# A change to a kernel

A Trainium2 kernel in raw Bass. Each change is traced through the code before it is run; then its result is given, and at the end why.

## The inputs

The reference program's inputs, by name, type and shape:

~~~text
x: float32 [8, 256, 512]
ctx_512: float32 [8, 256, 128]
L0_attn_w_in: float32 [2048, 512]
L0_attn_w_out: float32 [512, 1024]
L0_attn_conv_w: float32 [1024, 1, 4]
L0_attn_conv_b: float32 [1024]
L0_attn_D: float32 [1024]
L0_xattn_Wq: float32 [512, 512]
L0_xattn_Wkv_expand: float32 [1024, 128]
L0_xattn_Wout: float32 [512, 512]
L0_ffn_W_router: float32 [512, 8]
L0_ffn_We_gate: float32 [8, 512, 352]
L0_ffn_We_up: float32 [8, 512, 352]
L0_ffn_We_down: float32 [8, 352, 512]
L0_ffn_Ws_gate: float32 [512, 704]
L0_ffn_Ws_up: float32 [512, 704]
L0_ffn_Ws_down: float32 [704, 512]
~~~

## The kernel

This version passes the check below. Parts that the changes do not touch are left out, as marked.

~~~python
from contextlib import ExitStack
import concourse.bass as bass
from concourse import mybir
F32 = mybir.dt.float32
F32R = mybir.dt.float32r
BF16 = mybir.dt.bfloat16
I32 = mybir.dt.int32
U32 = mybir.dt.uint32
ALU = mybir.AluOpType
ACT = mybir.ActivationFunctionType
AX_X = mybir.AxisListType.X
P = 128
B, S, D = 8, 256, 512
T = B * S
GT = 512
GROUPS = T // GT
GB = GT // S
# ... lines 18 to 65 left out
        def sem(name):
            return ctx.enter_context(nc.semaphore(name))
# ... lines 68 to 423 left out
        self.q_hi, self.q_lo, self.o_hi, self.o_lo, self.kv_hi, self.kv_lo = (
            w.rearrange("p (c n) -> p c n", n=D) for w in at)
        self.units = [(w_kv, at[4], at[5]),
                      (w_q[0], at[0][:, 0:h], at[1][:, 0:h]), (w_q[1], at[0][:, h:n], at[1][:, h:n]),
                      (w_o[0], at[2][:, 0:h], at[3][:, 0:h]), (w_o[1], at[2][:, h:n], at[3][:, h:n])]
def cross_attention(nc, x1_dram, ctx_t, weights, x2_dram, left_ln, ident, xt, c_raw, res, ln, spare, c_hi, c_lo, split_dram,
                    rounded, own_a, own_b, shared):
    with ExitStack() as ctx:
        def sb(name, shape, dt=F32):
            return ctx.enter_context(nc.sbuf_tensor("b_" + name, shape, dt))
        def sem(name):
            return ctx.enter_context(nc.semaphore("b_" + name))
        def pair(name):
            return [sem(name + "_even"), sem(name + "_odd")]
        wq_hi, wq_lo, wkv_hi, wkv_lo = weights.q_hi, weights.q_lo, weights.kv_hi, weights.kv_lo
        wo_hi, wo_lo = weights.o_hi, weights.o_lo
        UH = HEADS // 2
        UC = DC // 2
        BT = S // P
        K_ROWS = 3 * HD
        M_ROWS = K_ROWS + 2
        LAST = GROUPS - 1
        KH, KL, QH, QL = range(4)
        mask = sb("mask", [P, 3 * P])
        pick = sb("pick", [P, HC, HD])
        spread = sb("spread", [P, HC, P], F32R)
        x_hi = sb("x_hi", [P, DC, S], F32R)
        x_lo = sb("x_lo", [P, DC, S], F32R)
        split = spare[:, 0:16 * S].rearrange("p (u s c t) -> p u s c t", u=2, s=4, c=UC)
        a_hi = spare[:, 16 * S:20 * S].rearrange("p (c t) -> p c t", c=DC)
        a_lo = spare[:, 20 * S:24 * S].rearrange("p (c t) -> p c t", c=DC)
        sk, sq = ((r[:, 0:2 * UH * S].rearrange("p (u i t) -> p u i t", u=2, i=UH),
                   sb(name, [P, 2, UH, S], F32R)[:]) for name, r in (("sk", rounded[1]), ("sq", rounded[0])))
        v = sb("v", [P, 2, BT, D])
        dump = sb("dump", [P, 2, 3 * P])
        peak = sb("peak", [P, 2, BT, UH])
        m_split = sb("m_split", [HD + UH, 2, S], F32R)
        m_hi, m_lo = m_split[0:UH], m_split[HD:HD + UH]
        pt = sb("pt", [P, HEADS, 3 * P])
        rinv = own_a[:, 2 * UH * S:2 * UH * S + S]
        r_hi = sb("r_hi", [P, S], F32R)
        r_lo = sb("r_lo", [P, S], F32R)
        a_raw = sb("a_raw", [P, DC, S])
        left_bias = sb("left_bias", [P, TILES])
        bln = Moments(sb, "x2", BT)
        ps_pj = ctx.enter_context(nc.psum_tensor("b_ps_pj", [P, 2, 512], F32))
        ps_s = ctx.enter_context(nc.psum_tensor("b_ps_s", [P, 2, 512], F32))
        ps_x = ctx.enter_context(nc.psum_tensor("b_ps_x", [P, 2, 512], F32))
        ps_o = ctx.enter_context(nc.psum_tensor("b_ps_o", [P, 2, 512], F32))
        consts = sem("consts")
        inputs_loaded = pair("inputs_loaded")
        res_loaded = sem("res_loaded")
        c_hi_done = sem("c_hi_done")
        c_lo_done = sem("c_lo_done")
        xkq_ready = sem("xkq_ready")
        xkq_hi_done = sem("xkq_hi_done")
        xkq_lo_done = sem("xkq_lo_done")
        split_stored = sem("split_stored")
        stack_loaded = pair("stack_loaded")
        v_ready = sem("v_ready")
        v_done = sem("v_done")
        s_ready = sem("s_ready")
        max_done = sem("max_done")
        m_ready = sem("m_ready")
        m_hi_done = sem("m_hi_done")
        m_lo_done = sem("m_lo_done")
        m_loaded = sem("m_loaded")
        e_ready = sem("e_ready")
        exp_done = sem("exp_done")
        cut_done = sem("cut_done")
        sums_o_ready = sem("sums_o_ready")
        rinv_lo_done = sem("rinv_lo_done")
        r_hi_o_kept = sem("r_hi_o_kept")
        spread_ready = sem("spread_ready")
        a_raw_done = sem("a_raw_done")
        a_hi_done = sem("a_hi_done")
        a_lo_done = sem("a_lo_done")
        out_ready = sem("out_ready")
        out_added = sem("out_added")
        ln_step = sem("ln_step")
        var_done = sem("var_done")
        rstd_done = sem("rstd_done")
        normed_done = sem("normed_done")
        normed_stored = sem("normed_stored")
        FIRST_T, END_T = -1, B + 1
        NORMED = B - GB
        spread_from = a_raw[:, 0:2].rearrange("p a t -> p (a t)").rearrange("p (c h m) -> p c h m", c=HC, h=HC)
        def real(b):
            return 0 <= b < B
        def half(tile, b):
            return tile[:, BT * (b % GB):BT * (b % GB) + BT]
# ... lines 515 to 521 stand in the diff
            return 6 * (b - GB) + 3 + 2 * u
        def q_count(b, u):
            return 6 * (b - GB) + 4 + 2 * u
        def split_count(b, u):
            return 32 * (2 * (b - GB) + u + 1)
        def sums_count(b):
            return 3 * b + 1
        def o_count(b, u):
            return 3 * b + 2 + u
        def inverse_count(b):
            return 2 * b + 1
        def inverse_lo_count(b):
            return 2 * b + 2
        def r_hi_count(b):
            return 1 + 3 * b + 1
        def o_kept_count(b, u):
            return 1 + 3 * b + 2 + u
        def order(b, u, i):
            return HEADS * b + UH * u + i
        block = ctx.enter_context(nc.Block())
        @block.sync
        def _(sp):
            def store_k(b, u):
                sp.wait_ge(xkq_lo_done, k_count(b, u))
                sp.wait_ge(stack_loaded[u], 96 * (b - 2))
                sp.dma_start(split_dram[b % 2, u, KH:KL + 1].rearrange("s p n -> p s n").bitcast(F32),
                             split[:, u, KH:KL + 1].rearrange("p s c t -> p s (c t)").bitcast(F32))\
                    .then_inc(split_stored, 16)
            def store_q(b, u):
                sp.wait_ge(xkq_lo_done, q_count(b, u))
                sp.dma_start(split_dram[b % 2, u, QH:QL + 1].rearrange("s p n -> p s n").bitcast(F32),
                             split[:, u, QH:QL + 1].rearrange("p s c t -> p s (c t)").bitcast(F32))\
                    .then_inc(split_stored, 16)
            def load_stack(b, u):
                if b >= GB:
                    sp.wait_ge(split_stored, split_count(b, max(u, int(b == GB))))
                    sp.wait_ge(e_ready, order(b - 2, u, UH - 1) + 1)
                for into, parts in ((sk, (KH, KL, KH)), (sq, (QL, QH, QH))):
                    for r, s in enumerate(parts):
                        sp.dma_start(into[b % 2][r * HD:(r + 1) * HD, u].rearrange("p (c h) t -> p c h t", c=UC).bitcast(F32),
                                     split_dram[b % 2, u, s].rearrange("(h r) (c t) -> r c h t", h=HC, c=UC).bitcast(F32))\
                            .then_inc(stack_loaded[u], 16)
            def load_peaks(b, u):
                sp.wait_ge(m_lo_done, 2 * b + u + 1)
                for r, m in ((K_ROWS, m_hi), (K_ROWS + 1, m_lo)):
                    sp.dma_start(sq[b % 2][r:r + 1, u].bitcast(F32), m[:, u].bitcast(F32)).then_inc(m_loaded, 16)
            def load_inputs(b):
                sp.wait_ge(xkq_ready, x_count(b - 2, 1))
                if b // GB == LAST:
                    sp.wait_ge(normed_stored, 16)
                sp.dma_start(half(xt, b), rows_of(x1_dram, b)).then_inc(inputs_loaded[b % 2], 16)
                sp.wait_ge(c_lo_done, b - 2 - GB + 1)
                sp.dma_start(c_raw[:, (b % 2) * S:(b % 2 + 1) * S],
                             ctx_t[b // GB][:, (b % 2) * S:(b % 2 + 1) * S]).then_inc(inputs_loaded[b % 2], 16)
            def load_res(b):
                if b >= GB:
                    sp.wait_ge(normed_stored, 16 + 16 * (b - 1))
                    sp.wait_ge(out_added, 2 * (b - 1))
                sp.dma_start(half(res, b), rows_of(x1_dram, b)).then_inc(res_loaded, 16)
            for u in range(2):
                load_stack(1, u)
            for t in range(FIRST_T, END_T):
                b = projected(t)
                if t == B - 1:
                    sp.wait_ge(e_ready, order(B - 2, 1, UH - 1) + 1)
                    shared.load_part(sp, 0)
                    shared.load_part(sp, 1)
                    sp.wait_ge(xkq_ready, x_count(B - 1, 1))
                    sp.wait_ge(normed_stored, 16 + 16 * (t - 2))
                    sp.dma_start(xt[:], x2_dram[0]).then_inc(inputs_loaded[0], 16)
                    sp.dma_start(own_b[:, 0:4 * GT].rearrange("p (t d) -> p t d", t=TILES), x2_dram[1])\
                        .then_inc(inputs_loaded[0], 16)
                if 0 <= t - 2 < NORMED:
                    sp.wait_ge(normed_done, TILES + BT * (t - 2) + BT)
                    sp.dma_start(rows_of(x2_dram, t - 2), half(res, t - 2)).then_inc(normed_stored, 16)
                if t == 1:
                    sp.wait_ge(normed_stored, 16)
                    load_res(0)
                    load_res(1)
                if real(t):
                    load_peaks(t, 1)
                if real(b + 2):
                    load_inputs(b + 2)
                if t < 0:
                    load_peaks(0, 0)
                if real(b):
                    store_k(b, 0)
                    store_q(b, 0)
                if real(t + 2) and t >= 0:
                    load_stack(t + 2, 0)
                if real(b):
                    store_k(b, 1)
                if t >= 0 and real(t + 1):
                    load_peaks(t + 1, 0)
                if real(b):
                    store_q(b, 1)
                if 2 <= t < B:
# ... lines 619 to 622 left out
                if real(t + 2) and t >= 0:
# ... lines 624 to 630 left out
        def _(pool):
# ... lines 632 to 639 left out
                pool.affine_select(out=diagonal, in_=diagonal, compare_op=ALU.is_ge, fill=0.0, base=0,
                                   pattern=[[0, 2], [1, P]], channel_multiplier=-1).then_inc(cut_done, 1)
            def rest(b, u):
                pool.wait_ge(a_hi_done, 2 * b + u + 1)
                cs = slice(UC * u, UC * u + UC)
                pool.tensor_tensor(a_lo[:, cs], a_raw[:, cs], a_hi[:, cs].bitcast(F32), ALU.subtract).then_inc(a_lo_done, 1)
            pool.memset(mask[:], 0.0).then_inc(consts, 1)
            pool.wait_ge(consts, 1)
            for c in (0, 2):
                pool.affine_select(out=mask[:, c * P:(c + 1) * P], in_=mask[:, c * P:(c + 1) * P], compare_op=ALU.is_ge,
                                   fill=MASKED, base=0, pattern=[[-1, P]], channel_multiplier=1).then_inc(consts, 1)
            context(GB)
            pool.memset(ln.power[:], -0.5).then_inc(consts, 1)
            pool.memset(bln.power[:], -0.5).then_inc(consts, 1)
            pool.memset(pick[:], 0.0).then_inc(consts, 1)
            pool.memset(a_raw[:, 0:2], 0.0).then_inc(consts, 1)
            pool.wait_ge(consts, 7)
            for c in range(HC):
                pool.memset(pick[:, c, c:HD:HC], 1.0).then_inc(consts, 1)
            pool.affine_select(out=spread_from, in_=spread_from, compare_op=ALU.not_equal, fill=1.0, base=0,
                               pattern=[[-1, HC], [-HD, HC], [0, HD]], channel_multiplier=1).then_inc(consts, 1)
            pool.wait_ge(consts, 12)
            for k in sk:
                pool.memset(k[K_ROWS:M_ROWS].bitcast(F32), 1.0).then_inc(consts, 1)
            pool.wait_ge(consts, 14)
            for t in range(0, B):
                if real(projected(t)):
                    context(projected(t))
                for u in range(2):
                    for i in range(UH):
                        cut(t, u, i)
                        if t == 0 and u == 0 and i == 7:
                            pool.wait_ge(var_done, 1)
                            pool.tensor_tensor(left_ln.rstd[:], left_ln.var[:], left_ln.power[:], ALU.pow)\
                                .then_inc(rstd_done, 1)
                        if t and u == 0 and i in (3, 4):
                            rest(t - 1, i - 3)
                if 0 <= t - 1 < NORMED:
                    pool.wait_ge(var_done, 1 + t)
                    pool.tensor_tensor(bln.rstd[:], bln.var[:], bln.power[:], ALU.pow).then_inc(rstd_done, 1)
        @block.scalar
        def _(act):
            act.preload_act_table_set("exp_and_others")
            def context(b):
                if b >= 2 * GB:
                    act.wait_ge(inputs_loaded[b % 2], 32 * (b // 2 - 1))
                act.wait_ge(v_ready, 2 * (b - 2) + 2)
                act.activation(c_hi[:, b % 2], c_raw[:, (b % 2) * S:(b % 2 + 1) * S], ACT.Copy).then_inc(c_hi_done, 1)
            def turned(b, u):
                act.wait_ge(xkq_ready, x_count(b, u))
                if b > GB:
                    act.wait_ge(xkq_ready, q_count(b - 1, 1))
                act.activation(x_hi[:, UC * u:UC * u + UC].rearrange("p c t -> p (c t)"), ps_pj[:, u], ACT.Copy)\
                    .then_inc(xkq_hi_done, 1)
            def keys(b, u):
                act.wait_ge(xkq_ready, k_count(b, u))
                if b > GB:
                    act.wait_ge(split_stored, split_count(b - 1, u))
                act.activation(split[:, u, KH].rearrange("p c t -> p (c t)"), ps_pj[:, u], ACT.Copy).then_inc(xkq_hi_done, 1)
            def queries(b, u):
                act.wait_ge(xkq_ready, q_count(b, u))
                act.activation(split[:, u, QH].rearrange("p c t -> p (c t)"), ps_pj[:, 1], ACT.Copy).then_inc(xkq_hi_done, 1)
            def peaks(b, u):
                act.wait_ge(m_ready, 2 * b + u + 1)
                if b:
                    act.wait_ge(m_loaded, 32 * (2 * (b - 1) + u + 1))
                act.activation(m_hi[:, u], ps_o[0:UH, 1 - u, 0:S], ACT.Copy).then_inc(m_hi_done, 1)
            def values(b, k):
                act.wait_ge(v_ready, 2 * b + k + 1)
                if b >= 2:
                    act.wait_ge(sums_o_ready, o_count(b - 2, 1))
                act.activation(v[:, b % 2, k], ps_pj[:, k], ACT.Copy).then_inc(v_done, 1)
            def exponent(b, u, i):
                act.wait_ge(e_ready, order(b, u, i) + 1)
                if b and u == 0 and i == 0:
                    act.wait_ge(sums_o_ready, o_count(b - 1, 1))
                act.activation(pt[:, UH * u + i], ps_x[:, i % 2, 0:3 * P], ACT.Exp, scale=SCALE).then_inc(exp_done, 1)
# ... lines 717 to 743 stand in the diff
                    act.wait_ge(spread_ready, 2 * b)
                act.activation(r_hi[:], rinv[:], ACT.Copy).then_inc(r_hi_o_kept, 1)
                for u in range(2):
                    act.wait_ge(sums_o_ready, o_count(b, u))
                    if b:
                        act.wait_ge(a_lo_done, 2 * (b - 1) + u + 1)
                    act.activation(a_raw[:, UC * u:UC * u + UC].rearrange("p c t -> p (c t)"), ps_o[:, u], ACT.Copy)\
                        .then_inc(r_hi_o_kept, 1)
            def attended(b, u):
                act.wait_ge(a_raw_done, 2 * b + u + 1)
                if b:
                    act.wait_ge(out_ready, 2 * b)
                cs = slice(UC * u, UC * u + UC)
                act.activation(a_hi[:, cs], a_raw[:, cs], ACT.Copy).then_inc(a_hi_done, 1)
            values(0, 0)
            values(0, 1)
            context(GB)
            turned(GB, 0)
            turned(GB, 1)
            keys(GB, 0)
            queries(GB, 0)
            peaks(0, 0)
            keys(GB, 1)
            queries(GB, 1)
            act.wait_ge(consts, 12)
            act.activation(spread[:], spread_from.rearrange("p c h m -> p c (h m)"), ACT.Copy).then_inc(r_hi_o_kept, 1)
            for t in range(B):
                for u in range(2):
                    for i in range(UH):
                        exponent(t, u, i)
                        fill(t, u, i)
                        if i == 4 and u == 0:
                            peaks(t, 1)
                        if i == 1 and u == 1 and real(t + 1):
                            peaks(t + 1, 0)
                        if t >= 1 and u == 0 and i in (2, 3):
                            attended(t - 1, i - 2)
                        if t == B - 1 and (u, i) in ((0, 6), (1, 1)):
                            shared.round_part(act, u)
                        if t == 0 and u == 1 and 3 <= i < 3 + TILES:
                            if i == 3:
                                act.wait_ge(ln_step, TILES + 7)
                            k = i - 3
                            act.activation(res[:, k], res[:, k], ACT.Identity, scale=left_ln.rstd[:, k:k + 1],
                                           bias=left_bias[:, k:k + 1]).then_inc(normed_done, 1)
                if t == B - 1:
                    shared.round_part(act, 2)
                keep(t)
            for u in range(2):
                attended(B - 1, u)
        @block.vector
        def _(dve):
            def turned(b, u):
                dve.wait_ge(xkq_hi_done, x_count(b, u))
                cs = slice(UC * u, UC * u + UC)
                dve.tensor_tensor(x_lo[:, cs].rearrange("p c t -> p (c t)"), ps_pj[:, u],
                                  x_hi[:, cs].rearrange("p c t -> p (c t)").bitcast(F32), ALU.subtract).then_inc(xkq_lo_done, 1)
            def keys(b, u):
                dve.wait_ge(xkq_hi_done, k_count(b, u))
                dve.tensor_tensor(split[:, u, KL].rearrange("p c t -> p (c t)"), ps_pj[:, u],
                                  split[:, u, KH].rearrange("p c t -> p (c t)").bitcast(F32), ALU.subtract)\
                    .then_inc(xkq_lo_done, 1)
            def queries(b, u):
                dve.wait_ge(xkq_hi_done, q_count(b, u))
                dve.tensor_tensor(split[:, u, QL].rearrange("p c t -> p (c t)"), ps_pj[:, 1],
                                  split[:, u, QH].rearrange("p c t -> p (c t)").bitcast(F32), ALU.subtract)\
                    .then_inc(xkq_lo_done, 1)
            def peaks(b, u):
                dve.wait_ge(m_hi_done, 2 * b + u + 1)
                dve.tensor_tensor(m_lo[:, u], ps_o[0:UH, 1 - u, 0:S], m_hi[:, u].bitcast(F32), ALU.subtract)\
                    .then_inc(m_lo_done, 1)
            def maxima(b, u, i):
                n = order(b, u, i)
                if n >= 2:
                    dve.wait_ge(max_done, n - 1)
                dve.wait_ge(s_ready, n + 1)
                for k, cols in ((0, slice(0, P)), (1, slice(P, 3 * P))):
                    ins = dve.tensor_tensor_reduce(dump[:, n % 2, cols], ps_s[:, n % 2, cols], mask[:, cols],
                                                   -1.0, 3e38, ALU.add, ALU.min, peak[:, u, k, i:i + 1])
                ins.then_inc(max_done, 1)
            def add(b, k):
                if k == 0:
                    dve.wait_ge(res_loaded, 16 * max(b + 1, GB))
                dve.wait_ge(out_ready, 2 * b + k + 1)
                r = half(res, b)[:, k]
                dve.tensor_tensor(r, ps_pj[:, 0], r, ALU.add).then_inc(out_added, 1)
            def norm_step(b, k):
                if 0 <= b < NORMED:
                    if k < BT:
                        dve.wait_ge(out_added, 2 * b + k + 1)
                    moments_step(dve, half(res, b), bln, k, ln_step, TILES + 7 + (BT + 6) * b, var_done)
            def normed(b, k):
                dve.wait_ge(rstd_done, 1 + b + 1)
                r = half(res, b)[:, k]
                dve.tensor_scalar(r, r, bln.mean[:, k:k + 1], bln.rstd[:, k:k + 1], ALU.subtract, ALU.mult)\
                    .then_inc(normed_done, 1)
            def invert(b):
                dve.wait_ge(sums_o_ready, sums_count(b))
                dve.reciprocal(rinv, ps_x[:, 0, 0:S]).then_inc(rinv_lo_done, 1)
                dve.wait_ge(r_hi_o_kept, r_hi_count(b))
                dve.tensor_tensor(r_lo[:], rinv[:], r_hi[:].bitcast(F32), ALU.subtract).then_inc(rinv_lo_done, 1)
            def normalize(b, u):
                dve.wait_ge(spread_ready, 2 * b + u + 1)
                a = a_raw[:, UC * u:UC * u + UC].rearrange("p c t -> p (c t)")
                dve.tensor_tensor(a, ps_o[:, u], a, ALU.mult).then_inc(a_raw_done, 1)
            def fill(t, u, i):
                b, o = projected(t), t - 1
                if u == 0:
# ... lines 852 to 862 stand in the diff
                        if t == B - 1:
# ... lines 864 to 872 stand in the diff
                            norm_step(o, 0)
                        if i == 3:
                            add(o, 1)
                            if t == B - 1:
                                shared.rest_part(dve, 1)
                        if i >= 4:
                            norm_step(o, i - 3)
            dve.wait_ge(consts, 3)
            for i in range(UH):
                maxima(0, 0, i)
                if i == 2:
                    turned(GB, 0)
                    turned(GB, 1)
                if i == 3:
                    keys(GB, 0)
            for i in range(UH):
                maxima(0, 1, i)
                if i == 0:
                    queries(GB, 0)
                if i == 1:
                    peaks(0, 0)
                    keys(GB, 1)
                if i == 5:
                    queries(GB, 1)
            for t in range(B):
                for u in range(2):
                    for i in range(UH):
                        if real(t + 1):
                            maxima(t + 1, u, i)
                        fill(t, u, i)
                        if t >= 1 and u == 0 and i in (1, 2):
                            normalize(t - 1, i - 1)
                        if u == 0 and i == 5:
                            peaks(t, 1)
                        if u == 1 and i == 2 and real(t + 1):
                            peaks(t + 1, 0)
                        if t == 0 and u == 0 and i < TILES + 3:
                            moments_step(dve, res, left_ln, i, ln_step, 0, var_done)
                        if t == 0 and u == 1 and i == 2:
                            dve.wait_ge(rstd_done, 1)
                            dve.scalar_tensor_tensor(left_bias[:], left_ln.mean[:], -1.0, left_ln.rstd[:], ALU.mult,
                                                     ALU.mult).then_inc(ln_step, 1)
                invert(t)
            for u in range(2):
                normalize(B - 1, u)
            for u in range(2):
                dve.wait_ge(a_hi_done, 2 * (B - 1) + u + 1)
                cs = slice(UC * u, UC * u + UC)
                dve.tensor_tensor(a_lo[:, cs], a_raw[:, cs], a_hi[:, cs].bitcast(F32), ALU.subtract).then_inc(a_lo_done, 1)
            shared.rest_part(dve, 2)
            for k in range(BT):
                dve.bn_stats(ln.stats[:, k], res[:, k])
            for k in range(BT):
                add(B - 1, k)
                dve.wait_ge(out_added, 2 * (B - 1) + k + 1)
                dve.bn_stats(ln.stats[:, BT + k], res[:, BT + k])
        @block.tensor
        def _(pe):
            def turn(b, u):
                pe.wait_ge(v_done, 2 * (b - 2) + u + 1)
                if u == 0 and b >= 2 * GB:
                    pe.wait_ge(inputs_loaded[b % 2], 32 * (b // 2 - 1))
                for c in range(UC):
                    for k in range(BT):
                        mm = pe.transpose(ps_pj[:, u, c * S + k * P:c * S + (k + 1) * P],
                                          half(xt, b)[:, k, (UC * u + c) * P:(UC * u + c + 1) * P], ident[:])
                mm.then_inc(xkq_ready, 1)
            def keys(b, u):
                if u == 0:
                    pe.wait_ge(c_lo_done, b - GB + 1)
                    pe.wait_ge(xkq_lo_done, x_count(b, 0))
                else:
                    pe.wait_ge(xkq_lo_done, q_count(b, 0))
                for c in range(UC):
                    cols = slice((UC * u + c) * P, (UC * u + c + 1) * P)
                    mm = three_pass(pe, ps_pj[:, u, c * S:(c + 1) * S], wkv_hi[:, 0, cols], wkv_lo[:, 0, cols],
                                    c_hi[:, b % 2], c_lo[:, b % 2], True, True)
                mm.then_inc(xkq_ready, 1)
            def query(b, c):
                if c == 0:
                    pe.wait_ge(xkq_lo_done, x_count(b, 1))
                if c == UC:
                    pe.wait_ge(xkq_lo_done, k_count(b, 1))
                cols = slice(c * P, (c + 1) * P)
                for j in range(DC):
                    mm = three_pass(pe, ps_pj[:, 1, c % UC * S:(c % UC + 1) * S], wq_hi[:, j, cols], wq_lo[:, j, cols],
                                    x_hi[:, j], x_lo[:, j], j == 0, j == DC - 1)
                if c % UC == UC - 1:
# ... lines 961 to 976 stand in the diff
            def out(b, k, part):
                t = b + 1
                pe.wait_ge(a_lo_done, 2 * b + part + 1)
# ... lines 980 to 989 stand in the diff
                for c in range(UC * part, UC * part + UC):
                    mm = three_pass(pe, ps_pj[:, 0], a_hi[:, c, rows], a_lo[:, c, rows], wo_hi[:, c], wo_lo[:, c],
                                    c == 0, c == DC - 1)
                if part == 1:
                    mm.then_inc(out_ready, 1)
            def scores(b, u, i):
                n = order(b, u, i)
                if i == 0 and b:
                    pe.wait_ge(stack_loaded[u], 96 * b)
                if n >= 2:
                    pe.wait_ge(max_done, n - 1)
                q, k = (s[b % 2][0:K_ROWS, u, i] for s in (sq, sk))
                for r in range(BT):
                    mm = pe.matmul(ps_s[:, n % 2, r * P:(1 + 2 * r) * P], q[:, r * P:(r + 1) * P], k[:, 0:(r + 1) * P],
                                   start=True, stop=True)
                mm.then_inc(s_ready, 1)
            def peaks(b, u):
                pe.wait_ge(max_done, order(b, u, UH - 1) + 1)
                t = b if u == 1 else b - 1
                if t >= 1:
                    pe.wait_ge(a_raw_done, 2 * (t - 1) + (1 if u == 1 else 2))
                for r in range(BT):
                    mm = pe.transpose(ps_o[0:UH, 1 - u, r * P:(r + 1) * P], peak[:, u, r], ident[:])
                mm.then_inc(m_ready, 1)
            def below_peak(b, u, i):
                n = order(b, u, i)
                if i == 0:
                    pe.wait_ge(consts, 14)
                    if b and u == 0:
                        pe.wait_ge(rinv_lo_done, inverse_count(b - 1))
                    pe.wait_ge(m_loaded, 32 * (2 * b + u + 1))
                if n >= 2:
                    pe.wait_ge(exp_done, n - 1)
                q, k = (s[b % 2][0:M_ROWS, u, i] for s in (sq, sk))
                for r in range(BT):
                    mm = pe.matmul(ps_x[:, i % 2, 2 * r * P:(2 + r) * P], k[:, r * P:(r + 1) * P], q[:, r * P:S],
                                   start=True, stop=True)
                mm.then_inc(e_ready, 1)
            def attend(b):
                pe.wait_ge(exp_done, HEADS * (b + 1) - 1)
                for c in range(DC):
                    pe.wait_ge(cut_done, HEADS * b + HC * (c + 1))
                    for r in range(BT):
                        for h in range(HC):
                            mm = pe.matmul(ps_x[h * HD:(h + 1) * HD, 0, r * P:S], pick[:, c],
                                           pt[:, HC * c + h, 2 * r * P:(2 + r) * P],
                                           start=c == 0 and r == 0, stop=c == DC - 1 and r == BT - 1)
                mm.then_inc(sums_o_ready, 1)
                pe.wait_ge(v_done, 2 * b + 2)
                for c in range(DC):
                    if c == 0:
                        pe.wait_ge(m_lo_done, 2 * b + 2)
                    if c == UC and real(b + 1):
                        pe.wait_ge(m_lo_done, 2 * b + 3)
                    if c % UC == 0 and b:
                        pe.wait_ge(a_raw_done, 2 * (b - 1) + c // UC + 1)
                    for r in range(BT):
                        for h in range(HC):
                            head = HC * c + h
                            mm = pe.matmul(ps_o[h * HD:(h + 1) * HD, c // UC, c % UC * S + r * P:(c % UC + 1) * S],
                                           v[:, b % 2, r, head * HD:(head + 1) * HD], pt[:, head, 2 * r * P:(2 + r) * P],
                                           start=r == 0, stop=r == BT - 1)
                    if c % UC == UC - 1:
                        mm.then_inc(sums_o_ready, 1)
            def spread_out(b):
                pe.wait_ge(rinv_lo_done, inverse_lo_count(b))
                if b == 0:
                    pe.wait_ge(r_hi_o_kept, 1)
                for u in range(2):
                    pe.wait_ge(r_hi_o_kept, o_kept_count(b, u))
                    for c in range(UC):
                        to = ps_o[:, u, c * S:(c + 1) * S]
                        pe.matmul(to, spread[:, UC * u + c], r_lo[:], start=True, stop=False)
                        mm = pe.matmul(to, spread[:, UC * u + c], r_hi[:], start=False, stop=True)
                    mm.then_inc(spread_ready, 1)
# ... lines 1065 to 1090 stand in the diff
                    value(0, i)
                if i == 2:
                    turn(GB, 0)
                    turn(GB, 1)
                if i == 3:
                    keys(GB, 0)
                if i in (5, 7):
                    query(GB, (i - 5) // 2)
            for i in range(UH):
                scores(0, 1, i)
                if i == 0:
                    peaks(0, 0)
                    keys(GB, 1)
                if i in (2, 4):
                    query(GB, UC + (i - 2) // 2)
            for t in range(B):
                for u in range(2):
                    for i in range(UH):
                        if real(t + 1):
                            scores(t + 1, u, i)
                        below_peak(t, u, i)
                        if t >= 1 and u == 0 and i == 1:
                            spread_out(t - 1)
                        if u == 0 and i == 4:
                            peaks(t, 1)
                        if u == 1 and i == 1 and real(t + 1):
                            peaks(t + 1, 0)
                        fill(t, u, i)
                attend(t)
            spread_out(B - 1)
            for k in range(BT):
                for part in range(2):
                    out(B - 1, k, part)
E_N = 8
DE = 352
DS = 704
E_UNITS = (P, P, DE - 2 * P)
S_UNITS = DS // P + 1
HALF = DS - (S_UNITS - 1) * P
S_ROWS = [slice(0, P)] * (S_UNITS - 1) + [slice(P - HALF, P)]
SLOTS = 256
BLOCKS = SLOTS // P
PAIRS = 2 * T // SLOTS
SINGLES = E_N - 1
E_TILES = PAIRS + SINGLES
SPAN = 3
NB = BLOCKS * PAIRS + SINGLES + 1
NT = T // P
F16 = mybir.dt.float16
class Routing:
    def __init__(self, sb):
        self.token_of = sb("token_of", [P, NB], I32)
        self.slot = sb("slot", [P, 2, NT], I32)
        self.weight = sb("weight", [P, 2, NT])
        self.expert_of = sb("expert_of", [P, E_TILES + 1], I32)
# ... lines 1146 to 1285 left out
def route(nc, x2_dram, w_router, sums, ln, ident, shared, we_gate_up, we_down, raw, xg, x2_rows,
          kept, x_next, x_others, rt):
    with ExitStack() as ctx:
        def sb(name, shape, dt=F32):
            return ctx.enter_context(nc.sbuf_tensor("r_" + name, shape, dt))
        def sem(name):
            return ctx.enter_context(nc.semaphore("r_" + name))
        xt = (x_next[:], *x_others, kept)
        lg_t = x_next[0:2 * E_N].rearrange("p t d -> p (t d)")
        before = sb("before", [P, P])
# ... lines 1296 to 1365 left out
        turned = sem("turned")
# ... lines 1367 to 1461 left out
        def _(dve):
# ... lines 1463 to 1488 left out
            dve.wait_ge(turned, 1)
# ... lines 1490 to 1590 left out
        def _(pe):
# ... lines 1592 to 1616 left out
            mm.then_inc(turned, 1)
# ... lines 1618 to 1642 left out
def experts(nc, x2_rows, w_gate_up, w_down, y_dram, ident, raw, xg, x2_first, x2_next, y, spare, shared, y_stored, rt):
    with ExitStack() as ctx:
        def sb(name, shape, dt=F32):
            return ctx.enter_context(nc.sbuf_tensor("e_" + name, shape, dt))
        def sem(name):
            return ctx.enter_context(nc.semaphore("e_" + name))
# ... lines 1649 to 1952 left out
        def _(pe):
# ... lines 1954 to 1966 left out
            def wait_inputs(m, k, c):
                if small(k):
                    pe.wait_ge(x_lo_done, count(m, k, HALVES, 1) + 1)
                elif c % HC2 == 0:
# ... lines 1971 to 2053 left out
        def sem(name):
            return ctx.enter_context(nc.semaphore("c_" + name))
# ... lines 2056 to 2304 left out
def layouts(inputs):
    import numpy as np
    def get(name):
        return np.asarray(inputs["L0_" + name])
    def square(name):
        return get(name).T.reshape(2, 2, P, D).transpose(0, 2, 1, 3).reshape(2, P, 2 * D)
    def gate_up(gate, up, width):
        both = np.stack([get(gate), get(up)], axis=-2)
# ... lines 2313 to 2315 left out
    def shared_gate_up():
        gate, up = get("ffn_Ws_gate"), get("ffn_Ws_up")
# ... lines 2318 to 2321 left out
    out = {
        "x_t": x.reshape(GROUPS, GT, DC, P).transpose(0, 3, 2, 1),
        "x_tok": x.reshape(GROUPS, TILES, P, D).transpose(0, 2, 1, 3),
        "w_in": get("attn_w_in").reshape(2, JC, P, DC, P).transpose(1, 4, 3, 0, 2).reshape(JC, P, 1024),
        "w_out": get("attn_w_out").reshape(D, JC // 2, 2, P).transpose(1, 3, 2, 0).reshape(JC // 2, P, 1024),
        "conv_w": get("attn_conv_w").reshape(JC, P, TAPS).transpose(1, 0, 2),
        "conv_b": get("attn_conv_b").reshape(JC, P).T,
        "gain": get("attn_D").reshape(JC, P).T,
        "ctx_t": ctx.reshape(GROUPS, GT, L).transpose(0, 2, 1),
        "w_q": square("xattn_Wq"),
        "w_kv": get("xattn_Wkv_expand").T,
        "w_o": square("xattn_Wout"),
        "w_router": get("ffn_W_router").reshape(DC, P, E_N).transpose(1, 0, 2),
        "we_gate_up": gate_up("ffn_We_gate", "ffn_We_up", DE),
        "we_down": get("ffn_We_down"),
        "ws_gate_up": shared_gate_up(),
        "ws_down": get("ffn_Ws_down"),
    }
    return {k: np.ascontiguousarray(v) for k, v in out.items()}
def kernel(**inputs):
# ... lines 2342 to 2348 left out
    out = nc.dram_tensor("out", (B, S, D), F32, kind="ExternalOutput").ap()
# ... lines 2350 to 2352 left out
~~~

## The check

Each version is built for the chip and then run in the instruction-level simulator with its race detector on. The run must end, and the outputs must be finite and agree with the reference within bounds. A version can fail by a data race, a semaphore race, a deadlock, NaN or inf, wrong values, a read of memory that it has not written, or a refusal by the build. The simulator fills memory that was never written with NaN and refuses most reads of bytes that still belong to an earlier tile.

## Change 1, to the kernel above

~~~diff
--- before.py
+++ after.py
@@ -515,7 +515,7 @@
         def rows_of(dram, b):
             return dram[b // GB][:, BT * (b % GB):BT * (b % GB) + BT]
         def projected(t):
-            return {-1: GB, 0: B}.get(t, t + 2)
+            return t + 3
         def x_count(b, u):
             return 6 * (b - GB) + u + 1
         def k_count(b, u):
@@ -717,27 +717,24 @@
             def fill(t, u, i):
                 b = projected(t)
                 if u == 0:
+                    if real(t + 1) and i < BT:
+                        values(t + 1, i)
                     if real(b):
-                        if i == 0:
+                        if i == 1:
                             context(b)
+                        if i == 2:
                             turned(b, 0)
-                        if i == 1:
                             turned(b, 1)
-                        if i == 2:
+                        if i == 4:
                             keys(b, 0)
-                        if i == 4:
+                        if i == 6:
                             queries(b, 0)
                 else:
                     if real(b):
                         if i == 0:
                             keys(b, 1)
-                        if i == 4:
+                        if i == 5:
                             queries(b, 1)
-                    if real(t + 1):
-                        if i == 5:
-                            values(t + 1, 0)
-                        if i == 6:
-                            values(t + 1, 1)
             def keep(b):
                 act.wait_ge(rinv_lo_done, inverse_count(b))
                 if b:
@@ -852,11 +849,11 @@
                     if i < BT and 0 <= t - 2 < NORMED:
                         normed(t - 2, i)
                     if real(b):
-                        if i < 2:
-                            turned(b, i)
-                        if i == 3:
+                        if i in (2, 3):
+                            turned(b, i - 2)
+                        if i == 4:
                             keys(b, 0)
-                        if i == 5:
+                        if i == 6:
                             queries(b, 0)
                     if i == 7 and real(o):
                         add(o, 0)
@@ -864,9 +861,9 @@
                             shared.rest_part(dve, 0)
                 else:
                     if real(b):
-                        if i == 1:
+                        if i == 0:
                             keys(b, 1)
-                        if i == 5:
+                        if i == 6:
                             queries(b, 1)
                     if real(o):
                         if i == 2:
@@ -961,16 +958,13 @@
                     mm.then_inc(xkq_ready, 1)
             def value(b, k):
                 t = b - 1
-                p = projected(t)
-                if t == 0:
-                    pe.wait_ge(xkq_lo_done, q_count(GB, 1) if k else k_count(GB, 0))
-                elif t >= 1 and k == 0:
-                    pe.wait_ge(out_added, 2 * t)
-                elif t >= 1:
-                    if real(p):
-                        pe.wait_ge(xkq_lo_done, q_count(p, 1))
-                    else:
-                        pe.wait_ge(v_done, 2 * t + 2)
+                p = projected(t - 1)
+                if t >= 2 and k == 0:
+                    pe.wait_ge(out_added, 2 * (t - 1))
+                elif t >= 0 and real(p):
+                    pe.wait_ge(xkq_lo_done, q_count(p, 1) if k else k_count(p, 0))
+                elif t >= 0:
+                    pe.wait_ge(v_done, 2 * t + 2)
                 rows = slice(k * P, (k + 1) * P)
                 three_pass(pe, ps_pj[:, k], c_hi[:, b % 2, rows], c_lo[:, b % 2, rows], wkv_hi[:, 1], wkv_lo[:, 1],
                            True, True).then_inc(v_ready, 1)
@@ -980,10 +974,10 @@
                 if part == 0:
                     if k == 1:
                         pe.wait_ge(out_added, 2 * b + 1)
-                    elif real(t + 2):
-                        pe.wait_ge(xkq_lo_done, k_count(t + 2, 0))
-                    elif t < B:
-                        pe.wait_ge(v_done, 2 * t + 1)
+                    elif real(projected(t)):
+                        pe.wait_ge(xkq_lo_done, k_count(projected(t), 0))
+                    elif real(t + 1):
+                        pe.wait_ge(v_done, 2 * (t + 1) + 1)
                     else:
                         pe.wait_ge(out_added, 2 * b)
                 rows = slice(k * P, (k + 1) * P)
@@ -1065,26 +1059,27 @@
             def fill(t, u, i):
                 b, o = projected(t), t - 1
                 if u == 0:
+                    if real(t + 1) and i == 0:
+                        value(t + 1, 0)
+                        value(t + 1, 1)
                     if real(b):
-                        if i == 0:
+                        if i == 1:
                             turn(b, 0)
                             turn(b, 1)
-                        if i == 2:
+                        if i == 3:
                             keys(b, 0)
-                        if i in (3, 4):
-                            query(b, i - 3)
+                        if i in (4, 5):
+                            query(b, i - 4)
                     if real(o) and i in (5, 6):
                         out(o, 0, i - 5)
                 else:
                     if real(b):
                         if i == 0:
                             keys(b, 1)
-                        if i in (3, 4):
-                            query(b, i - 1)
+                        if i in (4, 5):
+                            query(b, i - 2)
                     if real(o) and i in (1, 2):
                         out(o, 1, i - 1)
-                    if real(t + 1) and i in (5, 6):
-                        value(t + 1, i - 5)
             for i in range(UH):
                 scores(0, 0, i)
                 if i < BT:
~~~

### Trace

1. Hunks in order.
 - `projected` becomes `t + 3`: t = -1→2, 0→3, 1→4, …, 4→7, 5→8. It was 2, none, 3, 4, …, so batch b is now projected at step b-3, not b-2. The sync, Pool, ACT, DVE and PE programs all use it.
 - ACT `fill`: `values(t + 1, ·)` moves to the start of step t, `context`/`turned`/`keys`/`queries` move later. Touches `c_hi`, `x_hi`, `split`, `v`, `ps_pj`.
 - DVE `fill` (two hunks): slots for `turned`, `keys`, `queries`.
 - PE `value`: new waits on `out_added`, `xkq_lo_done`, `v_done`, for `ps_pj` banks 0 and 1.
 - PE `out`: waits for bank 0 through `projected(t)`.
 - PE `fill`: `value` first, then `turn`, `keys`, `query` at later slots.
 The sync program is not edited, but its `b = projected(t)` moves.

2. Does `value` find its bank free? At t=0, `value(1,0)` has p = projected(-1) = 2 and waits `k_count(2,0)` = 3. `value(1,1)` waits `q_count(2,1)` = 6. DVE does both in its prologue. At t=1, k=0 waits `k_count(3,0)`; no `out` ran at t=0, since o = -1. At t=2, k=0 waits `out_added` ≥ 2, the two adds of batch 0 made in step 1; k=1 waits `q_count(4,1)`. At t=6, p = 8 is not real, so k=1 waits `v_done` ≥ 14, the evacuation of values(6). Both banks are covered.

3. `turn(3, u)` writes `ps_pj[:, u]` after `v_done` ≥ 2*1+u+1, the copies of values(1), which ACT makes at i=0 and 1 of step 0. `keys(3,0)` waits `c_lo_done` ≥ 2 and `x_count(3,0)` = 7. `query(3,0)` enters bank 1 after `x_count(3,1)` = 8, `keys(3,1)` after `q_count(3,0)`, `query(3,2)` after `k_count(3,1)`. The index `query(b, i - 2)` at i = 4, 5 gives 2 and 3, as needed.

4. `out` at t=1 waits `k_count(4,0)`, so `keys(4,0)` has left bank 0. At t=5, projected is 8, so the wait is `v_done` ≥ 2*6+1 = 13, values(6,0) made at step 5. At t=7 neither is real and `out_added` ≥ 2*6 holds the bank. No fault in these.

5. Is `c_hi[:, 1]` overwritten too early? ACT `context(3)` waits `v_ready` ≥ 2*(3-2)+2 = 4, that is both `value(1, ·)` matmul groups. It stands at i=1 of step 0, after `values(1, 1)`. That closes on the wait.

6. Can the sync queue hang at step 0? Its order is `load_peaks(0,1)` (DVE u=0, i=5), `load_inputs(5)` (`xkq_ready` ≥ 8 and `c_lo_done` ≥ 2), `store_k(3,0)` (DVE i=4), `store_q(3,0)` (i=6), `load_stack(2,0)`, `store_k(3,1)` (u=1, i=0), `load_peaks(1,0)` (u=1, i=2), `store_q(3,1)`. PE's `below_peak(0,1,0)` needs only `load_peaks(0,1)`, which is first. `load_inputs(6)` is at t=1, where `if t == 1` already waits `normed_stored` ≥ 16. Pool's `context(3)` precedes `cut(0, …)`, but ACT reaches context(3) after exponents that need no cut of step 0. No cycle appears on the printed lines.

7. Next is `split` and `split_stored`. Four stores per batch each add 16, from `store_k`/`store_q` for u = 0, 1, and `split_count(b, u)` = 32*(2*(b-2)+u+1). For b=2 the targets are 32 and 64, for b=3 they are 96 and 128. At t=-1 the queue issues `store_k(2,0)`, `store_q(2,0)`, `store_k(2,1)`, `store_q(2,1)`. `if real(t + 2) and t >= 0` is false there, so no `split_stored` wait stands among them. Up to 64 may be in flight together.

8. ACT `keys(3,0)` now runs at i=4 of step 0, behind `act.wait_ge(split_stored, split_count(b - 1, u))` = 32. It then rewrites `split[:, 0, KH]`, which `store_k(2,0)` reads. Must the 32 come from the two u=0 stores? The u=1 stores need only `xkq_lo_done` ≥ 5 and 6, which DVE gives in its prologue. The Trainium skill's DMA page says completion is not FIFO per issuing engine, and that DMAs in flight sharing one semaphore can fill each other's count. 32 can come from a mix of the u=0 and u=1 stores' increments, while `store_k(2,0)` still reads.

9. Is there another path that orders ACT behind all of batch 2's stores? In the version before, `keys(3,0)` ran in step 1. There ACT's `exponent(1,0,0)` followed PE's `scores(2,0,0)`, whose `pe.wait_ge(stack_loaded[u], 96 * b)` = 192 needs `load_stack(2,0)`. That load follows the sync wait for 64 (`max(u, int(b == GB))` makes it 64), so all four stores were known complete. In the new step 0, PE runs `scores(1, …)`, which needs only 96, from the early `load_stack(1, u)` that waits for no store. `turned(3, ·)` waits `q_count(2,1)` on `xkq_ready`, compute only. No printed wait supplies the order.

10. The sync queue itself: at t=0 `load_stack(2,0)` waits `split_stored` ≥ 64, but now after `store_k(3,0)` and `store_q(3,0)` are issued. Were those held until 64? `store_k(3,0)` waits `xkq_lo_done` ≥ `k_count(3,0)` and `stack_loaded[0]` ≥ 96; behind it is ACT's 32. `store_q(3,0)` follows `queries(3,0)`, before `keys(3,1)`, the first ACT wait for 64. So six stores, 96 in all, can be outstanding against a wait for 64. It can be met with `store_q(2,1)` unfinished, and `load_stack(2,1)`, waiting for the same 64, would then read stale `split_dram[0, 1]`.

11. A middle trip, t=1: `load_stack(3,0)` waits 96, while both u=1 stores of batch 3 and the u=0 stores of batch 4 may already be issued, in sum 160. ACT's `keys(4,0)` waits the same 96 with 128 possibly issued. Formerly `load_stack(t + 2, 0)` stood between the u=0 and the u=1 stores of that same batch, so each target equalled everything then issued. The shift by one batch undid that spacing. The DRAM parity itself is sound: `store_k(4, ·)` writes half 0 after `stack_loaded[u]` ≥ 192.

12. Weighing: bank, context and queue-order checks close; the `split_stored` counts do not. The earliest fault is ACT's wait for 32 in `keys(3,0)` with four stores outstanding; the sync wait for 64 follows. Under it lies a possible data race on `split` and `split_dram`, but the detector should first meet the wait that different increments can satisfy. The forecast is a semaphore race on `split_stored`.

Verdict before the run: it fails with a semaphore race (chance of passing: 6 in 100).

### Result

The version failed with a semaphore race.

~~~text
SemaphoreRace: Activation (I-2328) waits for semaphore $158 b_split_stored >= 32, which can be met by SP (I-1681) (incremented it to 16), SP (I-1683) (incremented it to 32) and also by SP (I-1686) (incremented it to 48), SP (I-1688) (incremented it to 64): on hardware the wait may pass after either.
~~~

## Trying a fix

Step 8 found it: Activation's wait for 32 in `keys(3, 0)` needs the `u = 0` stores, I-1681 and I-1683, but the `u = 1` stores, I-1686 and I-1688, can supply it. Step 10 shows the same for `load_stack`. One semaphore per `u` separates them all.

~~~diff
--- before.py
+++ after.py
@@ -479,5 +479,5 @@
         xkq_hi_done = sem("xkq_hi_done")
         xkq_lo_done = sem("xkq_lo_done")
-        split_stored = sem("split_stored")
+        split_stored = pair("split_stored")
         stack_loaded = pair("stack_loaded")
         v_ready = sem("v_ready")
@@ -523,6 +523,6 @@
         def q_count(b, u):
             return 6 * (b - GB) + 4 + 2 * u
-        def split_count(b, u):
-            return 32 * (2 * (b - GB) + u + 1)
+        def split_count(b):
+            return 32 * (b - GB + 1)
         def sums_count(b):
             return 3 * b + 1
@@ -547,13 +547,13 @@
                 sp.dma_start(split_dram[b % 2, u, KH:KL + 1].rearrange("s p n -> p s n").bitcast(F32),
                              split[:, u, KH:KL + 1].rearrange("p s c t -> p s (c t)").bitcast(F32))\
-                    .then_inc(split_stored, 16)
+                    .then_inc(split_stored[u], 16)
             def store_q(b, u):
                 sp.wait_ge(xkq_lo_done, q_count(b, u))
                 sp.dma_start(split_dram[b % 2, u, QH:QL + 1].rearrange("s p n -> p s n").bitcast(F32),
                              split[:, u, QH:QL + 1].rearrange("p s c t -> p s (c t)").bitcast(F32))\
-                    .then_inc(split_stored, 16)
+                    .then_inc(split_stored[u], 16)
             def load_stack(b, u):
                 if b >= GB:
-                    sp.wait_ge(split_stored, split_count(b, max(u, int(b == GB))))
+                    sp.wait_ge(split_stored[u], split_count(b))
                     sp.wait_ge(e_ready, order(b - 2, u, UH - 1) + 1)
                 for into, parts in ((sk, (KH, KL, KH)), (sq, (QL, QH, QH))):
@@ -695,5 +695,5 @@
                 act.wait_ge(xkq_ready, k_count(b, u))
                 if b > GB:
-                    act.wait_ge(split_stored, split_count(b - 1, u))
+                    act.wait_ge(split_stored[u], split_count(b - 1))
                 act.activation(split[:, u, KH].rearrange("p c t -> p (c t)"), ps_pj[:, u], ACT.Copy).then_inc(xkq_hi_done, 1)
             def queries(b, u):
~~~

Each semaphore now gets two stores per batch, so its target is 32 * (b - GB + 1). The next batch's stores on it follow `keys(b + 1, u)`, which waits for that target, so no later increment can fill a `load_stack` wait. The patch takes one more semaphore, and a left-out use of `split_stored` would break. The bank, queue and input-load orders recounted for the shifted batch close, so passing is likely. Chance of passing: 84 in 100.

The patched version passed the check.

The pass confirms that `split_stored[u]` clears every wait on it in the check, on the simulator only since no chip ran it, and that no left-out use breaks. The patch cures the fault: each target now names the stores whose bytes are overwritten or loaded. It adds no wait, gives up none of the shift and costs one semaphore. The `load_stack` half was not run without the ACT half, so neither is proven alone.

## Why change 1 failed

A wait on a count is sound if each increment it did not count is ordered after the wait or after the counted ones, or if another wait has already shown the counted increments made. The Trainium skill's DMA page gives the ground: DMAs in flight on one semaphore can fill each other's count.

Before `return t + 3`, the path in step 9 protected ACT's wait in `keys(3, 0)`. On a chip, `split[:, 0, KH]` could be overwritten while `store_k(2, 0)` reads it, storing wrong values (not run).

The trace in hindsight. Step 8 decided it, and step 9 found the protection that was lost. Two overstatements. In step 1: "batch b is now projected at step b-3, not b-2". Batch 2 stood at t=-1, which is b-3, before the change too; only batches 3 to 7 moved. In step 11, "each target equalled everything then issued" holds for the `load_stack` waits only: before the change ACT's `keys(4, 0)` also waited for 96 with 128 possibly issued, and was safe because `scores(3, 0, 0)` needs a `load_stack(3, 0)` that had passed its own 96.

The failing run settles ACT's first wait. It stopped there, so the later waits in steps 10 and 11 were never reported as faults. Step 10 relies on the place of `load_stack(2, 1)`, which no printed line calls, so its stale read rests on left-out lines.

To carry over. When a pipeline stage moves, recount each semaphore that several DMAs or engines increment: at every wait, the target must equal all the increments that can have been issued by then, unless every uncounted one is ordered after the wait or after the counted ones, or another wait has already shown the counted increments made; a semaphore for each buffer in flight makes that easier to keep.
